# A change to a kernel

A Trainium2 kernel in Tile for eight cores. Each change is traced through the code before it is run; then its result is given, and at the end why.

## The inputs

From the reference program:

~~~python
kernel_name = 'mk_adj_resnorm_d2_adj_256_554312'
~~~

The reference program's inputs, by name, type and shape, before any split over the cores:

~~~text
x: bfloat16 [128, 128, 256]
adj: bfloat16 [128, 128, 128]
L0_gnn_W_t: bfloat16 [256, 256]
L0_gnn_b_t: bfloat16 [256]
L0_gnn_W_h: bfloat16 [256, 256]
L0_gnn_theta: bfloat16 [256, 256]
L1_gnn_w_se: bfloat16 [3, 256]
L1_gnn_b_se: bfloat16 [3]
L1_gnn_conv1_w: bfloat16 [256, 256, 1]
L1_gnn_bn1_g: bfloat16 [256]
L1_gnn_bn1_b: bfloat16 [256]
L1_gnn_bn1_m: bfloat16 [256]
L1_gnn_bn1_v: bfloat16 [256]
L1_gnn_conv2_w: bfloat16 [256, 256, 17]
L1_gnn_bn2_g: bfloat16 [256]
L1_gnn_bn2_b: bfloat16 [256]
L1_gnn_bn2_m: bfloat16 [256]
L1_gnn_bn2_v: bfloat16 [256]
L1_gnn_w_msg: bfloat16 [256, 256]
L1_gnn_b_msg: bfloat16 [256]
L1_gnn_w_ih: bfloat16 [768, 512]
L1_gnn_b_ih: bfloat16 [768]
L1_gnn_w_hh: bfloat16 [768, 256]
L1_gnn_b_hh: bfloat16 [768]
~~~

## The kernel

This version passes the check below.

~~~python
from types import SimpleNamespace
import concourse.bass as bass
from concourse import mybir
from concourse.libnrt import PhysicalAddress, logical_to_physical_core_id
from concourse.masks import make_identity
from concourse.replica_groups import get_dma_mask_from_physical
BF = mybir.dt.bfloat16
F32 = mybir.dt.float32
ACT = mybir.ActivationFunctionType
ALU = mybir.AluOpType
AX = mybir.AxisListType
PSB = {"A": 3, "X": 1, "Y": 1, "Z": 1, "B": 2}
G = 4
NG = 4
DEL = 0.25
EPS = 1e-5
def input_shard_spec():
    ax = ("core_a", "core_b", "hbm")
    return {
        "x": (ax, None, None), "adj": (ax, None, None),
        "L1_gnn_conv2_w": (None, "hbm", None),
        "L1_gnn_w_ih": (ax, None), "L1_gnn_w_hh": (ax, None),
    }
def kernel(tc, ins, outs):
    nc = tc.nc
    V, S, P, T, SY = nc.vector, nc.scalar, nc.gpsimd, nc.tensor, nc.sync
    out = outs[0][:, :, :]
    I = {k: v[tuple(slice(None) for _ in v.shape)] for k, v in ins.items()}
    with (
        tc.sbuf_pool(name="const", bufs=1) as cp,
        tc.sbuf_pool(name="work", bufs=2) as wp,
        tc.sbuf_pool(name="small", bufs=3) as sp,
        tc.psum_pool(name="ps", bufs=1) as pp,
    ):
        def psf(name="pf", tag="A"):
            return pp.tile([128, 512], F32, tag=tag, name=name, bufs=PSB[tag])
        def psb(name="pb", tag="A"):
            return pp.tile([128, 1024], BF, tag=tag, name=name, bufs=PSB[tag])
        nat = tc.sbuf_pool(name="nat", bufs=1)
        np_ = nat.__enter__()
        RW = cp.tile([128, 8, 1088], BF, name="RW")
        SW = cp.tile([128, 8, 1280], BF, name="SW")
        W16 = cp.tile([128, 2, 256], BF, name="W16")
        GW = cp.tile([128, 6, 768], BF, name="GW")
        land = [nc.dram_tensor(f"land{g}", [7, 128, n * 256], BF)[:, :, :] for g, n in enumerate((4, 4, 2, 2))]
        lands = [cp.tile([128, 7, n, 256], BF, name=f"lands{h}") for h, n in enumerate((1, 1, 1, 1))]
        spid = S.partition_id()
        vpid = V.partition_id()
        xg, ag = [], []
        for g in range(NG):
            xg.append(cp.tile([128, G, 256], BF, name=f"x{g}"))
            ag.append(cp.tile([128, G, 128], BF, name=f"adj{g}"))
        def load_group(g, q=SY):
            q.dma_start(out=xg[g][:], in_=I["x"][g * G:(g + 1) * G].rearrange("b n d -> n b d"))
            q.dma_start(out=ag[g][:], in_=I["adj"][g * G:(g + 1) * G].rearrange("b n m -> n b m"))
        w2n = np_.tile([128, 2, 128 * 17], BF, name="w2n")
        thWh = cp.tile([128, 2, 512], BF, name="thWh")
        Wt = cp.tile([128, 2, 256], BF, name="Wt")
        gwn = np_.tile([96, 768], BF, name="gwn")
        w1n = np_.tile([128, 2, 256], BF, name="w1n")
        wmn = np_.tile([128, 2, 256], BF, name="wmn")
        wsn = np_.tile([128, 256], BF, name="wsn")
        w2r = np_.tile([128, 2, 5, 128], BF, name="w2r")
        rw = np_.tile([128, 1088], BF, name="rw")
        sw = np_.tile([128, 1280], BF, name="sw")
        gw = np_.tile([128, 576], BF, name="gw")
        GWr = np_.tile([128, 8, 576], BF, name="GWr")
        btr = cp.tile([128, 256], BF, name="btr")
        btb = cp.tile([128, 256], BF, name="btb")
        ones0 = cp.tile([128, 128], BF, name="ones0")
        onec = cp.tile([128, 1], BF, name="onec")
        negdel = cp.tile([128, 1], BF, name="negdel")
        halfneg = cp.tile([128, 16], F32, name="halfneg")
        ident = cp.tile([128, 128], BF, name="ident")
        vec = {}
        def loadvec(q, nm, n):
            t = cp.tile([128, n], BF, name="v_" + nm)
            q.dma_start(out=t[:], in_=I["L1_gnn_" + nm].rearrange("(j p) -> p j", p=128))
            vec[nm] = t
        warm = cp.tile([128, 512], BF, name="warm")
        V.memset(warm[:], 0.0)
        V.memset(btr[:], 0.0)
        V.memset(onec[:], 1.0)
        V.memset(ones0[:], 0.0)
        V.memset(ones0[0:1, :], 1.0)
        V.memset(negdel[:], -DEL)
        bsr = cp.tile([128, 3], BF, name="bsr")
        V.memset(bsr[:], 0.0)
        mean = cp.tile([128, 128], BF, name="mean")
        V.memset(mean[:], -1.0 / 256)
        unit = cp.tile([128, 128], BF, name="unit")
        V.memset(unit[:], 0.0)
        V.memset(unit[0:1, :], 1.0 / (256 * DEL))
        posdel = cp.tile([128, 1], F32, name="posdel")
        V.memset(posdel[:], DEL)
        V.memset(wsn[:], 0.0)
        V.memset(halfneg[:], -0.5)
        make_identity(nc, ident[:])
        SY.dma_start(out=xg[0][:], in_=I["x"][0:G].rearrange("b n d -> n b d"))
        S.dma_start(out=ag[0][:], in_=I["adj"][0:G].rearrange("b n m -> n b m"))
        SY.dma_start(out=thWh[:, :, 0:256], in_=I["L0_gnn_theta"].rearrange("(k p) e -> p k e", p=128))
        S.dma_start(out=thWh[:, :, 256:512], in_=I["L0_gnn_W_h"].rearrange("(k p) e -> p k e", p=128))
        SY.dma_start(out=wmn[:], in_=I["L1_gnn_w_msg"].rearrange("(j p) c -> p j c", p=128))
        for nm in ("bn1_v", "bn1_g", "bn1_m", "bn1_b"):
            loadvec(P, nm, 2)
        loadvec(P, "b_hh", 6)
        loadvec(SY, "b_msg", 2)
        SY.dma_start(out=Wt[:], in_=I["L0_gnn_W_t"].rearrange("(k p) e -> p k e", p=128))
        SY.dma_start(out=w2n[:, 0], in_=I["L1_gnn_conv2_w"][0:128].rearrange("o c t -> o (c t)"))
        SY.dma_start(out=btr[0:1, :], in_=I["L0_gnn_b_t"].unsqueeze(0))
        SY.dma_start(out=wsn[0:3, :], in_=I["L1_gnn_w_se"])
        SY.dma_start(out=bsr[0:1, :], in_=I["L1_gnn_b_se"].unsqueeze(0))
        SY.dma_start(out=w2n[:, 1], in_=I["L1_gnn_conv2_w"][128:256].rearrange("o c t -> o (c t)"))
        load_group(1)
        SY.dma_start(out=w1n[:], in_=I["L1_gnn_conv1_w"].rearrange("(j p) c t -> p j (c t)", p=128))
        SY.dma_start(out=gwn[:, 0:512], in_=I["L1_gnn_w_ih"][:, :])
        SY.dma_start(out=gwn[:, 512:768], in_=I["L1_gnn_w_hh"][:, :])
        for nm in ("bn2_v", "bn2_g", "bn2_m", "bn2_b"):
            loadvec(SY, nm, 2)
        loadvec(SY, "b_ih", 6)
        def rsqrt(dst, src, n):
            P.tensor_tensor(out=dst, in0=src, in1=halfneg[:, 0:n], op=ALU.pow)
        cc_ctx = tc.collective(replica_groups=[list(range(8))], shared_outs=[RW[:], SW[:], GWr[:], *[l[:] for l in lands]] + land, sems=7 + NG)
        cc = cc_ctx.__enter__()
        SL = "R p f -> S p R f"
        phs, Ut, UT1, UT2 = [], [], [], []
        for i in range(2):
            t = cp.tile([128, 2, G, 4, 38], BF, name=f"ph{i}")
            V.memset(t[:].rearrange("p k b f n -> p (k b f) n")[:, :, 0:2], 0.0)
            V.memset(t[:].rearrange("p k b f n -> p (k b f) n")[:, :, 34:38], 0.0)
            phs.append(t)
            t = cp.tile([128, G, 128], BF, name=f"Ut{i}")
            V.memset(t[:], 0.0)
            V.memset(t[:, :, 5:7], 1.0)
            V.memset(t[:, :, 35:37], 1.0)
            Ut.append(t)
            t = cp.tile([128, 512], BF, name=f"UT1{i}")
            V.memset(t[:], 0.0)
            UT1.append(t)
            t = cp.tile([128, 512], BF, name=f"UT2{i}")
            V.memset(t[:], 0.0)
            UT2.append(t)
        K = tc.keep_in_program_order
        why = "the index is below 8, so its half is below 4"
        vtap = nc.s_assert_within(vpid >> 1, 0, 3, skip_runtime_bounds_check_because=why) * 4
        scol = nc.s_assert_within(spid >> 1, 0, 3, skip_runtime_bounds_check_because=why) * 64
        def pick_taps(ob):
            wv = w2n[:].rearrange("p k (c t) -> p k t c", t=17)
            V.tensor_copy(out=w2r[:, ob, 0:4], in_=wv[:, ob, bass.ds(vtap, 4)])
            V.tensor_copy(out=w2r[:, ob, 4], in_=wv[:, ob, 16])
        def share_raw():
            pt, p16 = psb("w2p"), psb("w16")
            for ob in range(2):
                for t in range(4):
                    T.transpose(pt[:, t * 256 + ob * 128:t * 256 + (ob + 1) * 128], w2r[:, ob, t], ident[:])
                T.transpose(p16[:, ob * 128:(ob + 1) * 128], w2r[:, ob, 4], ident[:])
            S.copy(out=rw[:, 0:1024], in_=pt[:])
            S.copy(out=rw[:, 1024:1088], in_=p16[:, bass.ds(scol, 64)])
            return cc.remote_dma_broadcast_einops(RW[:], rw[:], remote_sem=cc.sems[0], repeat=SL)
        def share_sums():
            for i, qs in enumerate((((0, 2), (1, 3)), ((0, 1), (2, 3)), ((0, 1, 2, 3),))):
                pq = psf("sums", "XYZ"[i])
                for q, taps in enumerate(qs):
                    for ob in range(2):
                        for t in taps:
                            T.matmul(pq[:, q * 256 + ob * 128:q * 256 + (ob + 1) * 128], lhsT=w2r[:, ob, t], rhs=ident[:], start=t == taps[0], stop=t == taps[-1])
                n = len(qs) * 256
                S.copy(out=sw[:, i * 512:i * 512 + n], in_=pq[:, 0:n])
            cc.remote_dma_broadcast_einops(SW[:], sw[:], remote_sem=cc.sems[1], repeat=SL)
        def share_gru():
            pt = psb("gwp", "B")
            for k in range(6):
                K(T.transpose(pt[:, k * 96:(k + 1) * 96], gwn[:, k * 128:(k + 1) * 128], ident[0:96, 0:96]))
            K(S.copy(out=gw[:], in_=pt[:, 0:576]))
            cc.remote_dma_broadcast_einops(GWr[:], gw[:], remote_sem=cc.sems[2], repeat=SL)
        def share_wait(i, inc):
            cc.wait_inc(cc.sems[i], inc, acquire=[(RW, SW, GWr)[i][:]], expected_ns=7000)
        def merge_tap16():
            K(S.copy(out=W16[:].rearrange("p k (v o) -> p k v o", v=4),
                   in_=RW[:, :, 1024:1088].rearrange("p (v k) o -> p k v o", k=2)))
        def merge_weights():
            for k in range(6):
                K(V.tensor_copy(out=GW[:, k].rearrange("p (r o) -> p r o", r=8), in_=GWr[:, :, k * 96:(k + 1) * 96]))
        def rawW(t, kb, ob):
            if t == 16:
                return W16[:, kb, ob * 128:(ob + 1) * 128]
            o = (t % 4) * 256 + ob * 128
            return RW[:, (t // 4) * 2 + kb, o:o + 128]
        def sumW(q, v, kb, ob):
            if v == 4:
                return rawW(16, kb, ob)
            return SW[:, 2 * v + kb, q * 256 + ob * 128:q * 256 + (ob + 1) * 128]
        def gruW(k, j):
            return GW[:, k, j * 128:(j + 1) * 128]
        sc, bb = {}, {}
        b1 = cp.tile([128, 2], F32, name="b1")
        b2 = cp.tile([128, 2], F32, name="b2")
        w1T = cp.tile([128, 2, 256], BF, name="w1T")
        wmT = cp.tile([128, 2, 256], BF, name="wmT")
        wsT = cp.tile([128, 2, 128], BF, name="wsT")
        def bn_consts(k):
            ve = cp.tile([128, 2], F32, name="ve" + k)
            K(P.tensor_scalar(out=ve[:], in0=vec[f"bn{k}_v"][:], scalar1=EPS, scalar2=None, op0=ALU.add))
            rs = cp.tile([128, 2], F32, name="rs" + k)
            rsqrt(rs[:], ve[:], 2)
            sc[k] = cp.tile([128, 2], F32, name="sc" + k)
            P.tensor_tensor(out=sc[k][:], in0=rs[:], in1=vec[f"bn{k}_g"][:], op=ALU.mult)
            t1 = cp.tile([128, 2], F32, name="t1" + k)
            P.tensor_tensor(out=t1[:], in0=sc[k][:], in1=vec[f"bn{k}_m"][:], op=ALU.mult)
            bb[k] = cp.tile([128, 2], F32, name="bb" + k)
            P.tensor_tensor(out=bb[k][:], in0=vec[f"bn{k}_b"][:], in1=t1[:], op=ALU.subtract)
        def fold_biases():
            def fold_bias(w, bias_ap, n, e):
                npart = w.shape[0]
                sm = sp.tile([npart, n], F32, tag="fsm", name="fsm")
                be = sp.tile([npart, n], F32, tag="fbe", name="fbe")
                be2 = sp.tile([npart, n], F32, tag="fbe2", name="fbe2")
                e.tensor_reduce(out=sm[:], in_=w, axis=AX.X, op=ALU.add)
                e.tensor_scalar(out=be[:], in0=sm[:], scalar1=-DEL, scalar2=None, op0=ALU.mult)
                e.tensor_tensor(out=be2[:], in0=be[:], in1=bias_ap, op=ALU.add)
                for q in range(n):
                    e.tensor_scalar(out=be[:, q:q + 1], in0=be2[:, q:q + 1], scalar1=1.0 / (256 * DEL), scalar2=None, op0=ALU.mult)
                    e.tensor_scalar(out=w[:, q], in0=w[:, q], scalar1=be[:, q:q + 1], scalar2=None, op0=ALU.add)
            return lambda: fold_bias(wmn[:], vec["b_msg"][:], 2, V)
        def transposes(srcs, dst_flat, tag="B"):
            pt = psb("wtp", tag)
            for q, s_ in enumerate(srcs):
                T.transpose(pt[:, q * 128:(q + 1) * 128], s_, ident[:])
            S.copy(out=dst_flat, in_=pt[:, 0:len(srcs) * 128])
        def keep_warm(n, tag="A"):
            pw = psf("warm", tag)
            for _ in range(n):
                T.matmul(pw[:], lhsT=warm[:, 0:128], rhs=warm[:], start=True, stop=True)
        def conv1_weights(fill):
            transposes([w1n[:, ob, kb * 128:(kb + 1) * 128] for kb in range(2) for ob in range(2)],
                       w1T[:].rearrange("p k o -> p (k o)"))
            fill()
            pw = psf("w1s", "Z")
            for ob in range(2):
                for kb in range(2):
                    T.matmul(pw[:, ob:ob + 1], lhsT=w1T[:, kb, ob * 128:(ob + 1) * 128], rhs=negdel[:], start=kb == 0, stop=kb == 1)
            return pw
        def conv1_bias(pw):
            V.tensor_tensor(out=b1[:], in0=pw[:, 0:2], in1=sc["1"][:], op=ALU.mult)
            V.tensor_tensor(out=b1[:], in0=b1[:], in1=bb["1"][:], op=ALU.add)
        def conv2_bias():
            bn_consts("2")
            P.tensor_scalar(out=b2[:], in0=bb["2"][:], scalar1=DEL, scalar2=None, op0=ALU.subtract)
        def msg_weights():
            transposes([wmn[:, ob, kb * 128:(kb + 1) * 128] for kb in range(2) for ob in range(2)],
                       wmT[:].rearrange("p k o -> p (k o)"))
            transposes([wsn[:, kb * 128:(kb + 1) * 128] for kb in range(2)], wsT[:].rearrange("p k o -> p (k o)"))
            pf = psf("fse", "X")
            for kb in range(2):
                T.matmul(pf[:, 0:3], lhsT=mean[:], rhs=wsT[:, kb, 0:3], start=kb == 0, stop=False)
            T.matmul(pf[:, 0:3], lhsT=unit[:], rhs=bsr[:], start=False, stop=True)
            return lambda: V.tensor_tensor(out=wsT[:, :, 0:3], in0=wsT[:, :, 0:3], in1=pf[:, 0:3].unsqueeze(1).broadcast_to([128, 2, 3]), op=ALU.add)
        brz = cp.tile([128, 4], F32, name="brz")
        bhn = cp.tile([128, 2], F32, name="bhn")
        hbhn = cp.tile([128, 2], F32, name="hbhn")
        bin_ = cp.tile([128, 2], F32, name="bin")
        def gru_bias():
            pw = psf("hhs", "B")
            for j in range(6):
                for kb in range(2):
                    T.matmul(pw[:, j:j + 1], lhsT=gruW(4 + kb, j), rhs=negdel[:], start=kb == 0, stop=kb == 1)
            bs_ = sp.tile([128, 6], F32, tag="bsum", name="bsum")
            V.tensor_tensor(out=bs_[:], in0=pw[:, 0:6], in1=vec["b_hh"][:], op=ALU.add)
            V.tensor_copy(out=bhn[:], in_=bs_[:, 4:6])
            V.tensor_scalar(out=hbhn[:], in0=bs_[:, 4:6], scalar1=0.5, scalar2=None, op0=ALU.mult)
            K(V.tensor_copy(out=bin_[:], in_=vec["b_ih"][:, 4:6]))
            V.tensor_tensor(out=brz[:], in0=bs_[:, 0:4], in1=vec["b_ih"][:, 0:4], op=ALU.add)
            V.tensor_scalar(out=brz[:], in0=brz[:], scalar1=0.5, scalar2=None, op0=ALU.mult)
        def norm_coeffs(mv, eps):
            rs = sp.tile([128, G], F32, tag="rs", name="rs")
            ve = sp.tile([128, G], F32, tag="ve", name="ve")
            V.tensor_scalar(out=ve[:], in0=mv[:, :, 1], scalar1=eps, scalar2=None, op0=ALU.add)
            rsqrt(rs[:], ve[:], G)
            nb = sp.tile([128, G], F32, tag="nb", name="nb")
            V.scalar_tensor_tensor(out=nb[:], in0=mv[:, :, 0], scalar=-1.0, in1=rs[:], op0=ALU.mult, op1=ALU.mult)
            return rs, nb
        def stageL0(g):
            start = g < 2
            x, a = xg[g], ag[g]
            fl = lambda t: t[:].rearrange("p b d -> p (b d)")
            xT = wp.tile([128, 2, 512], BF, tag="xT", name="xT")
            aT = wp.tile([128, 512], BF, tag="aT", name="aT", bufs=4)
            dege = sp.tile([128, G], F32, tag="dege", name="dege")
            nrm = sp.tile([128, G], F32, tag="nrm", name="nrm")
            fs = wp.tile([128, G, 256], BF, tag="fs", name="fs")
            het = wp.tile([128, G, 256], BF, tag="het", name="het")
            tg = wp.tile([128, G, 256], BF, tag="tg", name="tg")
            gate = wp.tile([128, G, 256], BF, tag="gate", name="gate")
            s1 = wp.tile([128, G, 256], BF, tag="s1", name="s1")
            h2 = lambda t, h: t[:, 2 * h:2 * h + 2].rearrange("p b d -> p (b d)")
            m = SimpleNamespace(x=x, aT=aT, het=het, gate=gate, s1=s1)
            def turn_x():
                pt = psb("xTp", "B")
                for kb in range(2):
                    for b in range(G):
                        T.transpose(pt[:, kb * 512 + b * 128:kb * 512 + (b + 1) * 128], x[:, b, kb * 128:(kb + 1) * 128], ident[:])
                S.copy(out=xT[:].rearrange("p k n -> p (k n)"), in_=pt[:])
            def turn_a():
                pt = psb("aTp", "B")
                for b in range(G):
                    T.transpose(pt[:, b * 128:(b + 1) * 128], a[:, b], ident[:])
                S.copy(out=aT[:], in_=pt[:, 0:512])
            def degrees():
                if g == 0:
                    deg = sp.tile([128, G], F32, tag="degs", name="degs")
                    V.tensor_reduce(out=deg[:], in_=a[:], axis=AX.X, op=ALU.add)
                    src = deg[:]
                else:
                    pdeg = psf("deg", "B")
                    for b in range(G):
                        T.matmul(pdeg[:, b:b + 1], lhsT=aT[:, b * 128:(b + 1) * 128], rhs=onec[:], start=True, stop=True)
                    src = pdeg[:, 0:G]
                V.tensor_scalar(out=dege[:], in0=src, scalar1=1e-6, scalar2=None, op0=ALU.add)
            def norms():
                rsqrt(nrm[:], dege[:], G)
            fh = {}
            def theta_mm(b):
                fh[b] = psf("fh")
                for kb in range(2):
                    T.matmul(fh[b][:], lhsT=xT[:, kb, b * 128:(b + 1) * 128], rhs=thWh[:, kb], start=kb == 0, stop=kb == 1)
            def theta_out(b, het_on_v=False):
                S.activation(out=fs[:, b], in_=fh[b][:, 0:256], func=ACT.Copy, scale=nrm[:, b:b + 1])
                if het_on_v:
                    V.tensor_copy(out=het[:, b], in_=fh[b][:, 256:512])
                else:
                    S.copy(out=het[:, b], in_=fh[b][:, 256:512])
            def theta_wh(b, het_on_v=False):
                theta_mm(b)
                theta_out(b, het_on_v)
            def gates(h):
                pg = psf("gate", "XY"[h] if g == 0 else "A")
                for q in range(2):
                    b = 2 * h + q
                    dst = pg[:, q * 256:(q + 1) * 256]
                    for kb in range(2):
                        T.matmul(dst, lhsT=xT[:, kb, b * 128:(b + 1) * 128], rhs=Wt[:, kb], start=kb == 0, stop=kb == 1 and not start)
                    if start:
                        T.matmul(dst, lhsT=ones0[:], rhs=btr[:], start=False, stop=True)
                src = pg[:]
                if not start:
                    V.tensor_tensor(out=tg[:, 2 * h:2 * h + 2], in0=pg[:].rearrange("p (b d) -> p b d", b=2), in1=btb[:].unsqueeze(1).broadcast_to([128, 2, 256]), op=ALU.add)
                    src = h2(tg, h)
                S.activation(out=h2(tg, h), in_=src, func=ACT.Tanh, scale=0.5)
            def gate_half(h):
                V.tensor_scalar(out=h2(gate, h), in0=h2(tg, h), scalar1=0.5, scalar2=0.5, op0=ALU.mult, op1=ALU.add)
            def fhom(h):
                ph = psf("fhom", "Z" if g == 0 and h == 0 else "A")
                for q in range(2):
                    b = 2 * h + q
                    T.matmul(ph[:, q * 256:(q + 1) * 256], lhsT=aT[:, b * 128:(b + 1) * 128], rhs=fs[:, b], start=True, stop=True)
                return ph
            def mix(h, ph, qs=(0, 1)):
                for q in qs:
                    b = 2 * h + q
                    V.scalar_tensor_tensor(out=s1[:, b], in0=ph[:, q * 256:(q + 1) * 256], scalar=nrm[:, b:b + 1], in1=het[:, b], op0=ALU.mult, op1=ALU.subtract)
            def front():
                turn_x()
                turn_a()
                front2()
            def front2():
                degrees()
                norms()
                for b in range(G):
                    theta_wh(b)
                front3()
            def front3():
                gates(0)
                gates(1)
                V.tensor_scalar(out=fl(gate), in0=fl(tg), scalar1=0.5, scalar2=0.5, op0=ALU.mult, op1=ALU.add)
                for h in range(2):
                    mix(h, fhom(h))
            m.theta_mm, m.theta_out = theta_mm, theta_out
            m.turn_x, m.turn_a, m.degrees, m.norms, m.theta_wh, m.gates, m.gate_half = turn_x, turn_a, degrees, norms, theta_wh, gates, gate_half
            m.fhom, m.mix, m.front, m.front3 = fhom, mix, front, front3
            return m
        def stageL0b(g, m):
            x, aT, het, gate, s1 = m.x, m.aT, m.het, m.gate, m.s1
            h2 = lambda t, h: t[:, 2 * h:2 * h + 2].rearrange("p b d -> p (b d)")
            u1 = wp.tile([128, G, 256], BF, tag="tg", name="u1")
            o = wp.tile([128, G, 256], BF, tag="o", name="o")
            om = wp.tile([128, G, 256], BF, tag="gate", name="om")
            ee = wp.tile([128, G, 256], BF, tag="het", name="ee")
            rl = wp.tile([128, G, 256], BF, tag="s1", name="rl")
            qq = wp.tile([128, G, 256], BF, tag="tg", name="qq")
            yy = wp.tile([128, G, 256], BF, tag="fs", name="yy")
            x1 = wp.tile([128, G, 256], BF, tag="x1", name="x1")
            mv = sp.tile([128, G, 2], F32, tag="mv", name="mv")
            rs = sp.tile([128, G], F32, tag="rs", name="rs")
            x1T = wp.tile([128, 2, 512], BF, tag="x1T", name="x1T", bufs=4)
            n = SimpleNamespace()
            def elu_a(h):
                V.tensor_tensor(out=h2(u1, h), in0=h2(gate, h), in1=h2(s1, h), op=ALU.mult)
            def elu_b(h):
                V.tensor_tensor(out=h2(o, h), in0=h2(u1, h), in1=h2(het, h), op=ALU.add)
            def elu_c(h):
                V.tensor_scalar(out=h2(om, h), in0=h2(o, h), scalar1=0.0, scalar2=None, op0=ALU.min)
                S.activation(out=h2(ee, h), in_=h2(om, h), func=ACT.Exp)
                V.tensor_scalar(out=h2(rl, h), in0=h2(o, h), scalar1=0.0, scalar2=None, op0=ALU.max)
            def elu(h):
                elu_a(h)
                elu_b(h)
                elu_c(h)
            def residual(h, eng=P):
                eng.tensor_tensor(out=h2(qq, h), in0=h2(rl, h), in1=h2(x, h), op=ALU.add)
            def stats(h):
                V.tensor_tensor(out=h2(yy, h), in0=h2(ee, h), in1=h2(qq, h), op=ALU.add)
                sts = [sp.tile([128, 6], F32, tag="st", name="st") for _ in range(2)]
                for q in range(2):
                    V.bn_stats(out=sts[q][:], in_=yy[:, 2 * h + q])
                for q in range(2):
                    V.bn_aggr(out=mv[:, 2 * h + q], in_=sts[q][:])
                ve = sp.tile([128, 2], F32, tag="ve", name="ve")
                V.tensor_scalar(out=ve[:], in0=mv[:, 2 * h:2 * h + 2, 1], scalar1=EPS, scalar2=None, op0=ALU.add)
                return ve
            def rstd(h, ve):
                rsqrt(rs[:, 2 * h:2 * h + 2], ve[:], 2)
            def apply(h):
                for q in range(2):
                    b = 2 * h + q
                    V.tensor_scalar(out=x1[:, b], in0=yy[:, b], scalar1=mv[:, b, 0:1], scalar2=rs[:, b:b + 1], op0=ALU.subtract, op1=ALU.mult)
            pt = {}
            def turn(h):
                pt[h] = psb("x1Tp", "B")
                for kb in range(2):
                    for q in range(2):
                        T.transpose(pt[h][:, kb * 256 + q * 128:kb * 256 + (q + 1) * 128], x1[:, 2 * h + q, kb * 128:(kb + 1) * 128], ident[:])
            def out_half(h):
                S.activation(out=x1T[:, :, h * 256:(h + 1) * 256], in_=pt[h][:, 0:512].rearrange("p (k n) -> p k n", k=2), func=ACT.Identity, bias=posdel[:])
            def back():
                for h in range(2):
                    elu(h)
                    residual(h)
                    rstd(h, stats(h))
                    apply(h)
                pt = psb("x1Tp", "A")
                for kb in range(2):
                    for b in range(G):
                        T.transpose(pt[:, kb * 512 + b * 128:kb * 512 + (b + 1) * 128], x1[:, b, kb * 128:(kb + 1) * 128], ident[:])
                S.activation(out=x1T[:].rearrange("p k n -> p (k n)"), in_=pt[:], func=ACT.Identity, bias=posdel[:])
                return x1T, aT
            n.elu_a, n.elu_b, n.elu_c = elu_a, elu_b, elu_c
            n.elu, n.residual, n.stats, n.rstd, n.apply, n.turn, n.out_half, n.back, n.res = elu, residual, stats, rstd, apply, turn, out_half, back, (x1T, aT)
            return n
        def stageL1(g, x1T, aT):
            ph = phs[g % 2]
            pv = ph[:].rearrange("p k b f n -> p (k b) f n")
            U = Ut[g % 2]
            U1, U2 = UT1[g % 2], UT2[g % 2]
            LV = wp.tile([128, 8, 8, 36], BF, tag="LV", name="LV")
            Ae = wp.tile([128, 512], BF, tag="Ae", name="Ae")
            A = wp.tile([128, 512], BF, tag="A", name="A")
            msg = wp.tile([128, G, 256], BF, tag="msg", name="msg")
            xnT = wp.tile([128, 2, 512], BF, tag="xnT", name="xnT", bufs=3)
            D1 = wp.tile([128, 8, 38], BF, tag="D1", name="D1")
            D3 = wp.tile([128, 8, 38], BF, tag="D3", name="D3")
            m = SimpleNamespace(res=(ph, LV, x1T, xnT))
            def conv1():
                for ob in range(2):
                    pc = psf("c1", "XY"[ob] if g == 0 else "A")
                    for kb in range(2):
                        T.matmul(pc[:], lhsT=w1T[:, kb, ob * 128:(ob + 1) * 128], rhs=x1T[:, kb], start=kb == 0, stop=kb == 1)
                    S.activation(out=ph[:, ob, :, :, 2:34].rearrange("p b f k -> p b k f"), in_=pc[:].rearrange("p (b k f) -> p b k f", b=G, f=4),
                                 func=ACT.Relu, bias=b1[:, ob:ob + 1], scale=sc["1"][:, ob:ob + 1])
            def sequences():
                q_ = lambda f, s_=0, n=36: pv[:, :, f, s_:s_ + n]
                sub = lambda o_, a_, b_, e=V: e.tensor_tensor(out=o_, in0=a_, in1=b_, op=ALU.subtract)
                sub(LV[:, 6], q_(0, 1), q_(3), P)
                sub(LV[:, 1], q_(2), q_(3))
                sub(D1[:], q_(0, 0, 38), q_(1, 0, 38))
                sub(D3[:], q_(2, 0, 38), q_(1, 0, 38), P)
                sub(LV[:, 3], q_(1), q_(3))
                sub(LV[:, 4], q_(1, 1), q_(3))
                sub(LV[:, 0], D1[:, :, 0:36], LV[:, 1])
                sub(LV[:, 2], D1[:, :, 1:37], LV[:, 1])
                sub(LV[:, 5], D3[:, :, 0:36], LV[:, 6])
                sub(LV[:, 7], D3[:, :, 1:37], LV[:, 6])
            def coords():
                ps_ = psf("s", "Z" if g == 0 else "A")
                for b in range(G):
                    for kb in range(2):
                        T.matmul(ps_[:, b * 4:b * 4 + 3], lhsT=x1T[:, kb, b * 128:(b + 1) * 128], rhs=wsT[:, kb, 0:3], start=kb == 0, stop=kb == 1)
                V.tensor_copy(out=U[:, :, 0:3], in_=ps_[:, 0:16].rearrange("p (b k) -> p b k", k=4)[:, :, 0:3])
                V.tensor_scalar(out=U[:, :, 32:35], in0=U[:, :, 0:3], scalar1=2.0, scalar2=None, op0=ALU.mult)
                sq3 = sp.tile([128, G, 3], F32, tag="sq3", name="sq3")
                V.tensor_tensor(out=sq3[:], in0=U[:, :, 0:3], in1=U[:, :, 0:3], op=ALU.mult)
                nsq = sp.tile([128, G], F32, tag="nsq", name="nsq")
                V.tensor_reduce(out=nsq[:], in_=sq3[:], axis=AX.X, op=ALU.add, negate=True)
                V.tensor_copy(out=U[:, :, 3:4], in_=nsq[:].unsqueeze(2))
                V.tensor_tensor(out=U[:, :, 4:5], in0=nsq[:].unsqueeze(2), in1=U[:, :, 3:4], op=ALU.subtract)
                V.tensor_copy(out=U[:, :, 37:39], in_=U[:, :, 3:5])
            def turn_u():
                pt = psb("Up", "B" if g == 0 else "A")
                for b in range(G):
                    T.transpose(pt[:, b * 128:(b + 1) * 128], U[:, b], ident[:])
                S.copy(out=U1[0:7, :], in_=pt[0:7, 0:512])
                S.copy(out=U2[0:7, :], in_=pt[32:39, 0:512])
            def dist():
                pd = psf("dist")
                for b in range(G):
                    bs = slice(b * 128, (b + 1) * 128)
                    T.matmul(pd[:, bs], lhsT=U1[:, bs], rhs=U2[:, bs], start=True, stop=True)
                S.activation(out=Ae[:], in_=pd[:], func=ACT.Exp)
            def edges():
                V.tensor_tensor(out=A[:], in0=Ae[:], in1=aT[:], op=ALU.mult)
            def messages():
                for h in range(2):
                    pm = psf("msg")
                    for q in range(2):
                        b = 2 * h + q
                        for kb in range(2):
                            T.matmul(pm[:, q * 256:(q + 1) * 256], lhsT=x1T[:, kb, b * 128:(b + 1) * 128], rhs=wmT[:, kb], start=kb == 0, stop=kb == 1)
                    S.activation(out=msg[:, 2 * h:2 * h + 2].rearrange("p b d -> p (b d)"), in_=pm[:], func=ACT.Relu)
            def gather():
                for ob in range(2):
                    pn = psf("nmp")
                    for b in range(G):
                        bs = slice(b * 128, (b + 1) * 128)
                        T.matmul(pn[:, bs], lhsT=msg[:, b, ob * 128:(ob + 1) * 128], rhs=A[:, bs], start=True, stop=True)
                    S.copy(out=xnT[:, ob], in_=pn[:])
            def all_():
                with tc.high_priority(offset=400):
                    coords()
                    conv1()
                    sequences()
                turn_u()
                dist()
                edges()
                messages()
                gather()
                return m.res
            m.conv1, m.sequences, m.coords, m.turn_u, m.dist, m.messages, m.gather, m.all, m.edges = conv1, sequences, coords, turn_u, dist, messages, gather, all_, edges
            return m
        def stageB(g, ph, LV, x1T, xnT):
            pv = ph[:].rearrange("p k b f n -> p (k b) f n")
            seq = {q: LV[:, q] for q in range(8)}
            seq[8] = pv[:, :, 3, 0:36]
            raw = lambda j, n: [(lambda kb, ob, t=4 * v + j: rawW(t, kb, ob)) for v in range(n)]
            sm = lambda q, n: [(lambda kb, ob, v=v: sumW(q, v, kb, ob)) for v in range(n)]
            def product(dst, taps, s_, ob):
                n = 2 * len(taps)
                i = 0
                for v, w in enumerate(taps):
                    for kb in range(2):
                        T.matmul(dst.rearrange("p (b r) -> p b r", b=G), lhsT=w(kb, ob), rhs=seq[s_][:, kb * G:(kb + 1) * G, v:v + 32],
                                 start=i == 0, stop=i == n - 1)
                        i += 1
            xcT = wp.tile([128, 2, 512], BF, tag="xcT", name="xcT")
            qs = lambda t, q: t[:, q * 128:(q + 1) * 128]
            def conv2(ob):
                c = SimpleNamespace()
                s2, bo = sc["2"][:, ob:ob + 1], b2[:, ob:ob + 1]
                def direct():
                    X = c.X = psf("X", "X")
                    product(qs(X, 0), raw(0, 5), 0, ob)
                    product(qs(X, 1), raw(1, 4), 5, ob)
                    product(qs(X, 2), raw(2, 4), 2, ob)
                    product(qs(X, 3), raw(3, 4), 7, ob)
                def sums():
                    Y, Z = c.Y, c.Z = psf("Y", "Y"), psf("Z", "Z")
                    product(qs(Z, 0), sm(4, 5), 8, ob)
                    product(qs(Y, 0), sm(0, 5), 1, ob)
                    product(qs(Y, 1), sm(1, 4), 6, ob)
                    product(qs(Y, 2), sm(2, 5), 3, ob)
                    product(qs(Y, 3), sm(3, 4), 4, ob)
                def combine_z():
                    Zs = c.Zs = wp.tile([128, 128], F32, tag="Zs", name="Zs")
                    S.activation(out=Zs[:], in_=c.Z[:, 0:128], func=ACT.Identity, scale=s2, bias=bo)
                def combine():
                    Y, Zs = c.Y, c.Zs
                    M = wp.tile([128, 2, 128], BF, tag="M", name="M")
                    S.activation(out=M[:].rearrange("p c n -> p (c n)"), in_=Y[:, 256:512], func=ACT.Copy, scale=s2)
                    Gs = wp.tile([128, 2, 128], BF, tag="Gs", name="Gs")
                    V.scalar_tensor_tensor(out=Gs[:], in0=Y[:, 0:256].rearrange("p (a n) -> p a n", a=2), scalar=s2,
                                           in1=Zs[:].unsqueeze(1).broadcast_to([128, 2, 128]), op0=ALU.mult, op1=ALU.add)
                    H = wp.tile([128, 2, 2, 128], BF, tag="H", name="H")
                    V.tensor_tensor(out=H[:], in0=Gs[:].unsqueeze(1).broadcast_to([128, 2, 2, 128]),
                                    in1=M[:].unsqueeze(2).broadcast_to([128, 2, 2, 128]), op=ALU.add)
                    H2 = wp.tile([128, 4, G, 32], BF, tag="H2", name="H2")
                    (P if g < NG - 1 else V).tensor_tensor(out=H2[:], in0=H[:].rearrange("p c a (b r) -> p (c a) b r", b=G),
                                    in1=x1T[:, ob].rearrange("p (b r f) -> p f b r", b=G, f=4), op=ALU.add)
                    c.H2 = H2
                def finish():
                    X, H2 = c.X, c.H2
                    Rr = wp.tile([128, 512], BF, tag="Rr", name="Rr")
                    V.scalar_tensor_tensor(out=Rr[:], in0=X[:], scalar=s2, in1=H2[:].rearrange("p f b r -> p (f b r)"), op0=ALU.mult, op1=ALU.add)
                    S.activation(out=xcT[:, ob].rearrange("p (b r f) -> p f b r", b=G, f=4), in_=Rr[:].rearrange("p (f b r) -> p f b r", f=4, b=G), func=ACT.Relu)
                def run():
                    sums()
                    with tc.high_priority(offset=400):
                        combine_z()
                        combine()
                    direct()
                    finish()
                c.combine_z = combine_z
                c.direct, c.sums, c.combine, c.finish, c.run = direct, sums, combine, finish, run
                return c
            conv2.xcT = xcT
            return conv2
        def stageG(g, x1T, xnT, xcT):
            if g == NG - 1:
                last_gru(g, x1T, xnT, xcT)
                return
            trz = wb.tile([128, 4, 512], BF, tag="trz", name="trz", bufs=1)
            kxs = [(2, xnT, 0), (3, xnT, 1), (4, x1T, 0), (5, x1T, 1), (0, xcT, 0), (1, xcT, 1)]
            for ob in range(4):
                pr = psf("rz", "B")
                for i, (k, m, mk) in enumerate(kxs):
                    T.matmul(pr[:], lhsT=gruW(k, ob), rhs=m[:, mk], start=i == 0, stop=i == 5)
                S.activation(out=trz[:, ob], in_=pr[:], func=ACT.Tanh, scale=0.5, bias=brz[:, ob:ob + 1])
            rz = wb.tile([128, 4, 512], BF, tag="rzg", name="rzg")
            for q in range(2):
                V.tensor_scalar(out=rz[:, 2 * q:2 * q + 2], in0=trz[:, 2 * q:2 * q + 2], scalar1=0.5 - 0.25 * q, scalar2=0.5 + 0.25 * q, op0=ALU.mult, op1=ALU.add)
            y2 = wb.tile([128, 2, 512], BF, tag="y2", name="y2")
            for ob in range(2):
                pgh = psf("ghn", "B")
                for kb in range(2):
                    T.matmul(pgh[:], lhsT=gruW(4 + kb, 4 + ob), rhs=x1T[:, kb], start=kb == 0, stop=kb == 1)
                pgi = psf("gin", "B")
                ki = [(2, xnT, 0), (3, xnT, 1), (0, xcT, 0), (1, xcT, 1)]
                for i, (k, m, mk) in enumerate(ki):
                    T.matmul(pgi[:], lhsT=gruW(k, 4 + ob), rhs=m[:, mk], start=i == 0, stop=i == 3)
                u = wb.tile([128, 512], BF, tag="gu", name="gu")
                V.scalar_tensor_tensor(out=u[:], in0=pgh[:], scalar=bhn[:, ob:ob + 1], in1=rz[:, ob], op0=ALU.add, op1=ALU.mult)
                v = wb.tile([128, 512], BF, tag="gv", name="gv")
                V.tensor_tensor(out=v[:], in0=pgi[:], in1=u[:], op=ALU.add)
                n_ = wb.tile([128, 512], BF, tag="gn", name="gn")
                S.activation(out=n_[:], in_=v[:], func=ACT.Tanh, bias=bin_[:, ob:ob + 1])
                nD = wb.tile([128, 512], BF, tag="gu", name="nD")
                V.tensor_scalar(out=nD[:], in0=n_[:], scalar1=DEL, scalar2=None, op0=ALU.add)
                d_ = wb.tile([128, 512], BF, tag="gd", name="gd")
                V.tensor_tensor(out=d_[:], in0=x1T[:, ob], in1=nD[:], op=ALU.subtract)
                p_ = wb.tile([128, 512], BF, tag="gv", name="gp")
                V.tensor_tensor(out=p_[:], in0=rz[:, 2 + ob], in1=d_[:], op=ALU.mult)
                V.tensor_tensor(out=y2[:, ob], in0=p_[:], in1=nD[:], op=ALU.add)
            py = psb("yT", "B")
            for b in range(G):
                for kb in range(2):
                    T.transpose(py[:, b * 256 + kb * 128:b * 256 + (kb + 1) * 128], y2[:, kb, b * 128:(b + 1) * 128], ident[:])
            mv = sp.tile([128, G, 2], F32, tag="mv", name="mv")
            for b in range(G):
                st = sp.tile([128, 6], F32, tag="st", name="st")
                V.bn_stats(out=st[:], in_=py[:, b * 256:(b + 1) * 256])
                V.bn_aggr(out=mv[:, b], in_=st[:])
            rs, nb = norm_coeffs(mv, 0.25 * EPS)
            ot = wb.tile([128, G * 256], BF, tag="ot", name="ot")
            for b in range(G):
                if g == NG - 2:
                    V.tensor_scalar(out=ot[:, b * 256:(b + 1) * 256], in0=py[:, b * 256:(b + 1) * 256], scalar1=mv[:, b, 0:1], scalar2=rs[:, b:b + 1], op0=ALU.subtract, op1=ALU.mult)
                else:
                    S.activation(out=ot[:, b * 256:(b + 1) * 256], in_=py[:, b * 256:(b + 1) * 256], func=ACT.Identity, scale=rs[:, b:b + 1], bias=nb[:, b:b + 1])
            ov = out.rearrange("(r g b) n d -> g r n b d", r=8, g=NG)[g]
            n = G if g < NG - 2 else 2
            for i in range(G // n):
                src, dst = ot[:, i * n * 256:(i + 1) * n * 256], land[g + i]
                to_rank0(src, [dst[r] for r in range(7)], dst, cc.sems[3 + g + i], [
                    (ov[0][:, i * n:(i + 1) * n], src.rearrange("n (b d) -> n b d", b=n))] + [
                    (ov[1:8, :, i * n + b], dst[:, :, b * 256:(b + 1) * 256]) for b in range(n)])
        def to_rank0(src, slots, land_ap, sem, stores):
            eng = mybir.EngineType
            for arm in tc.SwitchCoreId([eng.Pool, eng.SP]):
                r = arm.logical % 8
                first = arm.logical - r
                phys = [logical_to_physical_core_id(first + i, arm.node_id_4, trn_type="TRN2") for i in range(8)]
                masks = [get_dma_mask_from_physical(p, phys[0]) for p in phys]
                if r:
                    pa = PhysicalAddress.from_phys(phys[0], node_id=arm.node_id_4)
                    cc.remote_dma(slots[r - 1], src, remote_sem=sem, pid=pa.pnc, routing_id=pa.rid, dma_engine_mask=masks[r])
                else:
                    SY.dma_start(out=stores[0][0], in_=stores[0][1])
                    cc.wait_inc(sem, sum(bin(m).count("1") for m in masks[1:]), acquire=[land_ap])
                    for dst, from_ in stores[1:]:
                        SY.dma_start(out=dst, in_=from_)
        def last_gru(g, x1T, xnT, xcT):
            kxs = [(4, x1T, 0), (5, x1T, 1), (2, xnT, 0), (3, xnT, 1), (0, xcT, 0), (1, xcT, 1)]
            kgi = [(2, xnT, 0), (3, xnT, 1), (0, xcT, 0), (1, xcT, 1)]
            kgh = [(4, x1T, 0), (5, x1T, 1)]
            tags = (dict(R="A", Z="A", GH="B", GI="B"), dict(R="A", Z="X", GH="Z", GI="B"))
            obs = lambda ob: slice(ob * 256, (ob + 1) * 256)
            x1m = wb.tile([128, 2, 512], BF, tag="trz", name="x1m", bufs=1)
            V.tensor_scalar(out=x1m[:], in0=x1T[:], scalar1=DEL, scalar2=None, op0=ALU.subtract)
            hsl = lambda h: slice(h * 256, (h + 1) * 256)
            flat = lambda t: t.rearrange("p k n -> p (k n)")
            p = {}
            def mm(h, tag, j0, ks, part):
                if part == 0:
                    p[tag, h] = psf("g" + tag, tags[h][tag])
                for ob in range(2):
                    for i, (k, m, mk) in enumerate(ks):
                        if (m is xcT or (ob and len(ks) > 2)) == bool(part):
                            T.matmul(p[tag, h][:, obs(ob)], lhsT=gruW(k, j0 + ob), rhs=m[:, mk, hsl(h)], start=i == 0, stop=i == len(ks) - 1)
            R, GI, Z, GH = (lambda h, part: mm(h, "R", 0, kxs, part)), (lambda h, part: mm(h, "GI", 4, kgi, part)), (
                lambda h, part: mm(h, "Z", 2, kxs, part)), (lambda h: mm(h, "GH", 4, kgh, 0))
            st_ = [SimpleNamespace() for _ in range(2)]
            for q in st_:
                q.t = wb.tile([128, 2, 512], BF, tag="rzg", name="lt")
                q.rz = wp.tile([128, 512], BF, tag="Rr", name="lrz")
                q.gh = wp.tile([128, 512], BF, tag="H", name="lgh")
                q.n = wb.tile([128, 512], BF, tag="gn", name="ln")
                q.u = wb.tile([128, 512], BF, tag="gu", name="lu")
                q.y = wb.tile([128, 2, 256], BF, tag="y2", name="ly")
            for q in st_:
                q.v = wb.tile([128, 512], BF, tag="gv", name="lv")
                q.d = wb.tile([128, 2, 256], BF, tag="gd", name="ld")
                q.p = q.v
            def hid(h):
                for ob in range(2):
                    S.activation(out=st_[h].gh[:, obs(ob)], in_=p["GH", h][:, obs(ob)], func=ACT.Identity, scale=0.5, bias=hbhn[:, ob:ob + 1])
            def gate(h, tag, i):
                for ob in range(2):
                    S.activation(out=st_[h].t[:, i, obs(ob)], in_=p[tag, h][:, obs(ob)], func=ACT.Tanh, scale=0.5, bias=brz[:, 2 * i + ob:2 * i + ob + 1])
            def new_in_a(h):
                q = st_[h]
                V.scalar_tensor_tensor(out=q.u[:], in0=q.t[:, 0], scalar=1.0, in1=q.gh[:], op0=ALU.add, op1=ALU.mult)
            def new_in_b(h):
                q = st_[h]
                V.tensor_tensor(out=q.v[:], in0=p["GI", h][:], in1=q.u[:], op=ALU.add)
            def new_in(h):
                new_in_a(h)
                new_in_b(h)
            def new(h):
                for ob in range(2):
                    S.activation(out=st_[h].n[:, obs(ob)], in_=st_[h].v[:, obs(ob)], func=ACT.Tanh, bias=bin_[:, ob:ob + 1])
            def zed(h):
                V.tensor_scalar(out=st_[h].rz[:], in0=st_[h].t[:, 1], scalar1=0.25, scalar2=0.75, op0=ALU.mult, op1=ALU.add)
            def diff(h):
                V.tensor_tensor(out=st_[h].d[:], in0=x1m[:, :, hsl(h)], in1=st_[h].n[:].rearrange("p (k n) -> p k n", k=2), op=ALU.subtract)
            def blend(h):
                q = st_[h]
                V.tensor_tensor(out=q.p[:], in0=q.rz[:], in1=flat(q.d[:]), op=ALU.mult)
                V.tensor_tensor(out=flat(q.y[:]), in0=q.p[:], in1=q.n[:], op=ALU.add)
            def turn(h):
                py = st_[h].py = psb("lyT", "YA"[h])
                for b in range(2):
                    for kb in range(2):
                        T.transpose(py[:, b * 256 + kb * 128:b * 256 + (kb + 1) * 128], st_[h].y[:, kb, b * 128:(b + 1) * 128], ident[:])
            def stats(h):
                q = st_[h]
                q.mv = sp.tile([128, 2, 2], F32, tag="lmv", name="lmv")
                sts = [sp.tile([128, 6], F32, tag="st", name="st") for _ in range(2)]
                for b in range(2):
                    V.bn_stats(out=sts[b][:], in_=q.py[:, b * 256:(b + 1) * 256])
                for b in range(2):
                    V.bn_aggr(out=q.mv[:, b], in_=sts[b][:])
                ve = sp.tile([128, 2], F32, tag="lve", name="lve")
                V.tensor_scalar(out=ve[:], in0=q.mv[:, :, 1], scalar1=0.25 * EPS, scalar2=None, op0=ALU.add)
                q.rs = sp.tile([128, 2], F32, tag="lrs", name="lrs")
                rsqrt(q.rs[:], ve[:], 2)
                q.ot = wb.tile([128, 2, 256], BF, tag="lot", name="lot")
            def norm(h, b):
                q = st_[h]
                V.tensor_scalar(out=q.ot[:, b], in0=q.py[:, b * 256:(b + 1) * 256], scalar1=q.mv[:, b, 0:1], scalar2=q.rs[:, b:b + 1], op0=ALU.subtract, op1=ALU.mult)
            ov = out.rearrange("(r g h b) n d -> g h b n r d", r=8, g=NG, h=2)[g]
            def send(i):
                h, bs = ((0, (0,)), (0, (1,)), (1, (0,)), (1, (1,)))[i]
                ot, dst = st_[h].ot, lands[i]
                to_rank0(ot[:, bs[0]:bs[-1] + 1].rearrange("p b d -> p (b d)"), [dst[:, r].rearrange("p b d -> p (b d)") for r in range(7)],
                         dst[:], cc.sems[3 + NG + i],
                         [(ov[h][bs[0]:bs[-1] + 1, :, 0].rearrange("b n d -> n b d"), ot[:, bs[0]:bs[-1] + 1])] +
                         [(ov[h, b][:, 1:8], dst[:, :, i]) for i, b in enumerate(bs)])
            et = mybir.EngineType
            with tc.manual_schedule(engines={et.PE, et.Activation, et.DVE}):
                GH(0)
                R(0, 0)
                hid(0)
                GI(0, 0)
                Z(0, 0)
                GH(1)
                R(0, 1)
                gate(0, "R", 0)
                GI(0, 1)
                new_in(0)
                hid(1)
                Z(0, 1)
                gate(0, "Z", 1)
                new(0)
                R(1, 0)
                R(1, 1)
                zed(0)
                gate(1, "R", 0)
                diff(0)
                blend(0)
                new_in_a(1)
                GI(1, 0)
                GI(1, 1)
                Z(1, 0)
                turn(0)
                Z(1, 1)
                stats(0)
                new_in_b(1)
                gate(1, "Z", 1)
                new(1)
                norm(0, 0)
                norm(0, 1)
            send(0)
            send(1)
            with tc.manual_schedule(engines={et.PE, et.Activation, et.DVE}):
                diff(1)
                zed(1)
                blend(1)
                turn(1)
                stats(1)
                norm(1, 0)
                norm(1, 1)
            send(2)
            send(3)
        b = {}
        et = mybir.EngineType
        with tc.manual_schedule(engines={et.PE, et.Activation, et.DVE, et.Pool}):
            keep_warm(6, "Z")
            f0, f1 = stageL0(0), stageL0(1)
            fold_msg = fold_biases()
            f0.turn_x()
            f0.degrees()
            f0.norms()
            bn_consts("1")
            f0.turn_a()
            fold_msg()
            f0.theta_wh(0, True)
            f0.theta_wh(1, True)
            pick_taps(0)
            f0.theta_wh(2, True)
            f0.theta_wh(3, True)
            f0.gates(0)
            f0.gates(1)
            p0 = f0.fhom(0)
            p1 = f0.fhom(1)
            k0 = stageL0b(0, f0)
            f0.gate_half(0)
            f0.mix(0, p0)
            pick_taps(1)
            inc = share_raw()
            f1.turn_x()
            k0.elu_a(0)
            f0.gate_half(1)
            k0.elu_b(0)
            f0.mix(1, p1, (0,))
            k0.elu_c(0)
            k0.residual(0)
            f0.mix(1, p1, (1,))
            k0.elu_a(1)
            k0.elu_b(1)
            k0.elu_c(1)
            f1.turn_a()
            share_sums()
            f1.theta_mm(0)
            f1.theta_mm(1)
            v0 = k0.stats(0)
            k0.rstd(0, v0)
            k0.residual(1, V)
            f1.degrees()
            pw = conv1_weights(lambda: f1.theta_mm(2))
            fold_se = msg_weights()
            v1 = k0.stats(1)
            k0.rstd(1, v1)
            f1.norms()
            for g in (2, 3):
                P.memset(xg[g][:, 0, 0:1], 0.0)
                P.memset(ag[g][:, 0, 0:1], 0.0)
                load_group(g)
            conv2_bias()
            k0.apply(0)
            k0.turn(0)
            k0.out_half(0)
            conv1_bias(pw)
            k0.apply(1)
            k0.turn(1)
            k0.out_half(1)
            fold_se()
            for q in range(3):
                f1.theta_out(q, True)
            l0 = stageL1(0, *k0.res)
            l0.coords()
            l0.conv1()
            share_wait(0, inc)
            share_wait(1, inc)
            merge_tap16()
            f1.theta_mm(3)
            f1.gates(0)
            l0.sequences()
            f1.theta_out(3, True)
            f1.gates(1)
            share_gru()
            share_wait(2, inc)
            l0.turn_u()
            b[0] = l0.res
            conv = stageB(0, *b[0])
            c0, c1 = conv(0), conv(1)
            pb = psf("btb", "B")
            T.matmul(pb[:, 0:256], lhsT=ones0[:], rhs=btr[:], start=True, stop=True)
            S.copy(out=btb[:], in_=pb[:, 0:256])
            c0.direct()
            q0 = f1.fhom(0)
            l0.dist()
            q1 = f1.fhom(1)
            k1 = stageL0b(1, f1)
            f1.gate_half(0)
            f1.mix(0, q0)
            k1.elu_a(0)
            f1.gate_half(1)
            k1.elu_b(0)
            f1.mix(1, q1)
            k1.elu_c(0)
            k1.residual(0)
            l0.messages()
            k1.elu_a(1)
            l0.edges()
            k1.elu_b(1)
            k1.elu_c(1)
            k1.residual(1)
            c0.sums()
            c0.combine_z()
            merge_weights()
            c0.combine()
            l0.gather()
            a = {2: stageL0(2)}
            a[2].turn_x()
            a[2].turn_a()
            v0 = k1.stats(0)
            k1.rstd(0, v0)
            c0.finish()
            c1.sums()
            a[2].degrees()
            a[2].norms()
            for q in range(3):
                a[2].theta_mm(q)
            v1 = k1.stats(1)
            k1.rstd(1, v1)
            c1.combine_z()
            c1.combine()
            k1.apply(0)
            k1.apply(1)
            for q in range(2):
                a[2].theta_out(q)
            c1.direct()
            k1.turn(0)
            k1.out_half(0)
            a[2].theta_out(2)
            k1.turn(1)
            k1.out_half(1)
            c1.finish()
        nat.__exit__(None, None, None)
        wbp = tc.sbuf_pool(name="workb", bufs=2)
        wb = wbp.__enter__()
        a[1] = k1.res
        a[2].theta_wh(3)
        a[2].front3()
        gru_bias()
        for g in range(NG):
            if g + 1 < NG:
                b[g + 1] = stageL1(g + 1, *a.pop(g + 1)).all()
            if g + 3 < NG:
                a[g + 3] = stageL0(g + 3)
                a[g + 3].front()
            if g + 2 < NG:
                a[g + 2] = stageL0b(g + 2, a[g + 2]).back()
            if g:
                conv = stageB(g, *b[g])
                conv(0).run()
                conv(1).run()
            stageG(g, *b.pop(g)[2:], conv.xcT)
        cc_ctx.__exit__(None, None, None)
        wbp.__exit__(None, None, None)
~~~

## The check

Each version is built for the chip and then run in the instruction-level simulator with its race detector on. The run must end, and the outputs must be finite and agree with the reference within bounds. A version can fail by a data race, a semaphore race, a deadlock, NaN or inf, wrong values, a read of memory that it has not written, or a refusal by the build. The simulator fills memory that was never written with NaN and refuses most reads of bytes that still belong to an earlier tile. Tile gives a tile its slot at its first write; tiles of one tag take their slots in the order in which the code first writes them, while other ready work may be reordered; a deadlock over slots is found when the kernel is built.

## Change 1, to the kernel above

~~~diff
--- before.py
+++ after.py
@@ -338,11 +338,11 @@
                     b = 2 * h + q
                     dst = pg[:, q * 256:(q + 1) * 256]
                     for kb in range(2):
-                        T.matmul(dst, lhsT=xT[:, kb, b * 128:(b + 1) * 128], rhs=Wt[:, kb], start=kb == 0, stop=kb == 1 and not start)
-                    if start:
+                        T.matmul(dst, lhsT=xT[:, kb, b * 128:(b + 1) * 128], rhs=Wt[:, kb], start=kb == 0, stop=kb == 1 and g == 2)
+                    if g != 2:
                         T.matmul(dst, lhsT=ones0[:], rhs=btr[:], start=False, stop=True)
                 src = pg[:]
-                if not start:
+                if g == 2:
                     V.tensor_tensor(out=tg[:, 2 * h:2 * h + 2], in0=pg[:].rearrange("p (b d) -> p b d", b=2), in1=btb[:].unsqueeze(1).broadcast_to([128, 2, 256]), op=ALU.add)
                     src = h2(tg, h)
                 S.activation(out=h2(tg, h), in_=src, func=ACT.Tanh, scale=0.5)
~~~

### Trace

1. The diff, hunk by hunk.
   - Hunk 1, line 1: in `gates`, the stop flag of the second `Wt` matmul becomes `kb == 1 and g == 2`. It touches the bank of `pg` and no index.
   - Hunk 1, line 2: the bias matmul's guard changes from `if start` to `if g != 2`. Operands are `ones0` and `btr`, destination a 256-column half of `pg`.
   - Hunk 1, line 3: the VectorE add of `btb` into `tg` is guarded by `g == 2`. No tile, tag, semaphore or shape is declared anew.

2. Which trips change? `start = g < 2`, and `g` is 0, 1, 2, 3.
   - g=0 and g=1: stop is False on `kb == 1`, the bias matmul runs, and `src` stays `pg[:]`. These match the old code.
   - g=2: stop is True on `kb == 1`, there is no bias matmul, and the add runs. Also unchanged.
   - g=3: this used the add and now uses the matmul.

   `start` remains assigned but unread, which is legal Python. Only `a[3].front()`, called in the main loop at g=0, differs.

3. Are `ones0` and `btr` still alive at g=3? Both come from `cp`, not from the `nat` pool closed by `nat.__exit__`. `V.memset(btr[:], 0.0)` fills all 128 rows, and the DMA into `btr[0:1, :]` puts the bias in row 0. `ones0` is zeroed, then `V.memset(ones0[0:1, :], 1.0)`. No later line writes either. They are [128,128] and [128,256] bf16 in SBUF, legal stationary and moving operands; the output is 256 fp32 columns, half a bank. Closed by those memsets.

4. Accumulation in `pg` for g=3, h=0.
   - q=0, columns 0:256: kb=0 has start True, kb=1 has start False and stop False, and the bias matmul has start False and stop True.
   - q=1, columns 256:512: the same three.

   Does q=1's start damage q=0? The Trainium skill's PSUM page says that `first_mm` clears the written bits of the whole 2 KiB bank and leaves the data. In code order q=0 has had its third matmul by then, so its sum is complete; q=1's later matmuls touch only their own columns. h=1 repeats this on another `pg` tile.

5. This call lies outside `manual_schedule`. Could q=1's start slip ahead of q=0's bias matmul? The bias matmul's inputs were finished in the prologue: `pb`'s matmul, from the same `ones0` and `btr`, already ran inside the manual block. The other matmuls wait on `xT`, which one `S.copy` writes whole, and on `Wt`, loaded long before. The added matmul therefore waits on nothing later than its neighbours do, and stands ahead of q=1 in code order. No printed line makes q=1 ready earlier.

6. The reader of `pg`. For g=3, `src = pg[:]` is [128,512] fp32 PSUM, and `S.activation(out=h2(tg, h), in_=src, func=ACT.Tanh, scale=0.5)` reads it after both halves. ScalarE may read PSUM, and the output is SBUF bf16, also 512 wide. Tile orders PE writes against that read and holds the slot until it ends. The removed VectorE add takes its own dependencies with it; there is no hand-written wait beside it.

7. Slots. `tg` at g=3 now gets its first write from ScalarE instead of VectorE. The tag "tg" has 2 slots, and the tail of its first writes is u1(1), qq(1), tg(2), tg(3), u1(2), qq(2), unchanged in code order. tg(3) takes qq(1)'s slot; qq(1) was last read in `k1.stats(1)`, before the main loop. u1(2) needs tg(2), last read by the `gate` line of `front3` for g=2, also earlier. Tag "A" keeps 3 slots and the same tile sequence; `pg` is released after the tanh, whose only new need is that `tg` slot. No cycle arises.

8. Is `btb` still needed and written? Yes: `S.copy(out=btb[:], in_=pb[:, 0:256])` precedes `a[2].front3()`, which reads it. Nothing is left unwritten.

9. Values at g=3. The bias matmul contributes 1·btr[0, d] to every row, the same number `btb` holds: it came from that product and is a bf16 value copied exactly. The sum stays fp32 until the tanh, where the old path rounded it to bf16 in `tg` first. The result differs only by less rounding.

10. Weighing. No fault was found. The riskiest new access is the third matmul into a half of the g=3 gate bank; `start=False, stop=True` on the same columns, issued before the other half opens, closes it. A residual risk is only a shift of the automatic schedule around g=3. The forecast is a pass.

Verdict before the run: it passes the check (chance of passing: 95 in 100).

### Result

The version passed the check.

## Why change 1 passed

A near version read memory that it had not written, or went out of bounds:

~~~text
concourse.bass_interp.WorkerFailure: Worker process crashed during simulation: 2 (exit code 1), 4 (exit code 1), 5 (exit code 1), 7 (exit code 1), 8 (exit code 1)
Worker 2 raised RuntimeError: Attempt to read data for sbuf tensor btb_142 (id: 35) accessed memory that's uninitialized
(The other workers' errors are in this exception's `raised`, and on stderr.)
~~~

From that version to this one:

~~~diff
--- before.py
+++ after.py
@@ -339,9 +339,9 @@
                     dst = pg[:, q * 256:(q + 1) * 256]
                     for kb in range(2):
-                        T.matmul(dst, lhsT=xT[:, kb, b * 128:(b + 1) * 128], rhs=Wt[:, kb], start=kb == 0, stop=kb == 1 and g == 1)
-                    if g != 1:
+                        T.matmul(dst, lhsT=xT[:, kb, b * 128:(b + 1) * 128], rhs=Wt[:, kb], start=kb == 0, stop=kb == 1 and g == 2)
+                    if g != 2:
                         T.matmul(dst, lhsT=ones0[:], rhs=btr[:], start=False, stop=True)
                 src = pg[:]
-                if g == 1:
+                if g == 2:
                     V.tensor_tensor(out=tg[:, 2 * h:2 * h + 2], in0=pg[:].rearrange("p (b d) -> p b d", b=2), in1=btb[:].unsqueeze(1).broadcast_to([128, 2, 256]), op=ALU.add)
                     src = h2(tg, h)
~~~

The change keeps the `btb` add only for g=2 and gives g=3 the bias through `T.matmul(dst, lhsT=ones0[:], rhs=btr[:], start=False, stop=True)`. For g=0 and g=1 nothing changes.

The easiest break is reading `btb` before it exists. Its only writer is `S.copy(out=btb[:], in_=pb[:, 0:256])`, which the code places after `f1.gates(0)` and `f1.gates(1)`. The one group that now reads it is g=2, in `a[2].front3()`, after that copy. The near version tested `g == 1`, so `f1.gates(0)` read `btb` first, and the message names `btb_142` as uninitialized. In the original kernel `start = g < 2` kept both early groups off `btb`.

The g=3 matmul reads `ones0` and `btr`, both in the `const` pool and filled at the start. In code order it ends the first half's sum before the second half's start. By the Trainium skill, a start clears written bits over the bank but leaves data, so the finished half survives. The sum is the old one without its rounding to bf16 in `tg` before the tanh, since `btb` is the same product.

The deciding rule is that a tile filled by a copy, as `btb` is, must be written, in code order, before a VectorE add reads it. It comes from the message and the code.

On a chip. No chip run of this version is shown, and a pass in the simulator leaves that open.

The trace in hindsight. The forecast was right. Step 8 decided it: the `S.copy` into `btb` precedes `a[2].front3()`, the only remaining reader. Step 4 closed the accumulation in the g=3 bank.

Step 7 has one false list: "the tail of its first writes is u1(1), qq(1), tg(2), tg(3), u1(2), qq(2)". The tail goes on with u1(3), qq(3), written in the loop at g=1. The slot pairs it named hold: tg(3) takes the slot of qq(1), and u1(2) that of tg(2).

The pass settles the residual doubt in step 10 about a shifted automatic schedule, for this build and in the simulator only.

To carry over. When a group condition moves between a bias added from a precomputed tile and a bias matmul, place each group's read of that tile against the line that first writes it, and check that the matmul closes its sum before another start in the same bank.
